# Reordering of the softmax block-transpose, second-norm statistics and first MLP column work across the attention loop's engines

A Trainium2 kernel in raw Bass, reviewed for correctness before it was run.

## The reference

~~~python
import numpy as np
import jax
import jax.numpy as jnp
def _softmax(x, axis=-1):
    return jax.nn.softmax(x, axis=axis)
def _gelu(x):
    return jax.nn.gelu(x, approximate=True)
def _silu(x):
    return jax.nn.silu(x)
def _sigmoid(x):
    return jax.nn.sigmoid(x)
def _layernorm(x, axis=-1, eps=1e-05):
    m = jnp.mean(x, axis=axis, keepdims=True)
    v = jnp.var(x, axis=axis, keepdims=True)
    return (x - m) / jnp.sqrt(v + eps)
def _scatter_add(tgt, idx, src, axis=0):
    return tgt.at[idx].add(src)
def _segment_sum(src, seg, n):
    return jax.ops.segment_sum(src, seg, n)
kernel_name = 'mk_cond_seq_d1_seqx_r4_b30a02'
def setup_inputs(seed: int=0):
    np.random.seed(seed)
    _w = jnp.asarray
    def _rec_inputs():
        import jax
        import jax.numpy as jnp
        _rk = jax.random.key(seed)
        x = 7.22e-05 + 1 * jax.random.normal(jax.random.fold_in(_rk, 1), (2, 1024, 256), jnp.float32)
        _lenS = 1024 - jax.random.randint(jax.random.fold_in(_rk, 7), (2,), 0, max(1, 1024 // 4) + 1, jnp.int32)
        _lenS2 = 1024 - jax.random.randint(jax.random.fold_in(_rk, 8), (2,), 0, max(1, 1024 // 4) + 1, jnp.int32)
        cond_1024 = 0.0061147 + 1.02565 * jax.random.normal(jax.random.fold_in(_rk, 11), (2, 256), jnp.float32)
        return (x, cond_1024)
    x, cond_1024 = _rec_inputs()
    def _L0_cond_setup():
        import jax, jax.numpy as jnp
        import numpy as np
        DIM = 256
        MLP_RATIO = 4
        EPS = 1e-06
        def rmsnorm(x, w):
            return x * jax.lax.rsqrt(jnp.mean(x * x, axis=-1, keepdims=True) + EPS) * w
        def film(x, cond, w, b):
            ss = cond @ w + b
            scale, shift = jnp.split(ss, 2, axis=-1)
            return x * (1.0 + scale[:, None, :]) + shift[:, None, :]
        key = jax.random.key(seed)
        ks = jax.random.split(key, 16)
        B, N, D = (4, 512, DIM)
        H = D * MLP_RATIO
        s = lambda fan_in: 1.0 / np.sqrt(fan_in)
        return {'x': jax.random.normal(ks[0], (B, N, D), jnp.float32), 'cond': jax.random.normal(ks[1], (B, D), jnp.float32), 'norm1_w': jnp.ones((D,), jnp.float32), 'film1_w': jax.random.normal(ks[2], (D, 2 * D), jnp.float32) * s(D), 'film1_b': jnp.zeros((2 * D,), jnp.float32), 'q_w': jax.random.normal(ks[3], (D, D), jnp.float32) * s(D), 'q_b': jnp.zeros((D,), jnp.float32), 'k_w': jax.random.normal(ks[4], (D, D), jnp.float32) * s(D), 'k_b': jnp.zeros((D,), jnp.float32), 'v_w': jax.random.normal(ks[5], (D, D), jnp.float32) * s(D), 'v_b': jnp.zeros((D,), jnp.float32), 'proj_w': jax.random.normal(ks[6], (D, D), jnp.float32) * s(D), 'proj_b': jnp.zeros((D,), jnp.float32), 'norm2_w': jnp.ones((D,), jnp.float32), 'film2_w': jax.random.normal(ks[7], (D, 2 * D), jnp.float32) * s(D), 'film2_b': jnp.zeros((2 * D,), jnp.float32), 'mlp_w1': jax.random.normal(ks[8], (D, H), jnp.float32) * s(D), 'mlp_b1': jnp.zeros((H,), jnp.float32), 'mlp_w2': jax.random.normal(ks[9], (H, D), jnp.float32) * s(H), 'mlp_b2': jnp.zeros((D,), jnp.float32)}
    _L0_cond_all = _L0_cond_setup()
    _L0_cond_in = {k: v for k, v in _L0_cond_all.items() if k in ('norm1_w', 'film1_w', 'film1_b', 'q_w', 'q_b', 'k_w', 'k_b', 'v_w', 'v_b', 'proj_w', 'proj_b', 'norm2_w', 'film2_w', 'film2_b', 'mlp_w1', 'mlp_b1', 'mlp_w2', 'mlp_b2')}
    del _L0_cond_all
    return {'x': x, 'cond_1024': cond_1024, 'L0_cond_norm1_w': _L0_cond_in['norm1_w'], 'L0_cond_film1_w': _L0_cond_in['film1_w'], 'L0_cond_film1_b': _L0_cond_in['film1_b'], 'L0_cond_q_w': _L0_cond_in['q_w'], 'L0_cond_q_b': _L0_cond_in['q_b'], 'L0_cond_k_w': _L0_cond_in['k_w'], 'L0_cond_k_b': _L0_cond_in['k_b'], 'L0_cond_v_w': _L0_cond_in['v_w'], 'L0_cond_v_b': _L0_cond_in['v_b'], 'L0_cond_proj_w': _L0_cond_in['proj_w'], 'L0_cond_proj_b': _L0_cond_in['proj_b'], 'L0_cond_norm2_w': _L0_cond_in['norm2_w'], 'L0_cond_film2_w': _L0_cond_in['film2_w'], 'L0_cond_film2_b': _L0_cond_in['film2_b'], 'L0_cond_mlp_w1': _L0_cond_in['mlp_w1'], 'L0_cond_mlp_b1': _L0_cond_in['mlp_b1'], 'L0_cond_mlp_w2': _L0_cond_in['mlp_w2'], 'L0_cond_mlp_b2': _L0_cond_in['mlp_b2']}
def reference(x, cond_1024, L0_cond_norm1_w, L0_cond_film1_w, L0_cond_film1_b, L0_cond_q_w, L0_cond_q_b, L0_cond_k_w, L0_cond_k_b, L0_cond_v_w, L0_cond_v_b, L0_cond_proj_w, L0_cond_proj_b, L0_cond_norm2_w, L0_cond_film2_w, L0_cond_film2_b, L0_cond_mlp_w1, L0_cond_mlp_b1, L0_cond_mlp_w2, L0_cond_mlp_b2):
    import jax
    import jax.numpy as jnp
    def _L0_cond_ref(x, cond, norm1_w, film1_w, film1_b, q_w, q_b, k_w, k_b, v_w, v_b, proj_w, proj_b, norm2_w, film2_w, film2_b, mlp_w1, mlp_b1, mlp_w2, mlp_b2):
        import jax, jax.numpy as jnp
        import numpy as np
        DIM = 256
        MLP_RATIO = 4
        EPS = 1e-06
        def rmsnorm(x, w):
            return x * jax.lax.rsqrt(jnp.mean(x * x, axis=-1, keepdims=True) + EPS) * w
        def film(x, cond, w, b):
            ss = cond @ w + b
            scale, shift = jnp.split(ss, 2, axis=-1)
            return x * (1.0 + scale[:, None, :]) + shift[:, None, :]
        B, N, D = x.shape
        x_in = x
        h = film(rmsnorm(x, norm1_w), cond, film1_w, film1_b)
        Q = h @ q_w + q_b
        K = h @ k_w + k_b
        V = h @ v_w + v_b
        scores = jnp.einsum('bnd,bmd->bnm', Q, K) * D ** (-0.5)
        attn = jax.nn.softmax(scores, axis=-1)
        out = jnp.einsum('bnm,bmd->bnd', attn, V)
        x = x_in + (out @ proj_w + proj_b)
        x_in = x
        h = film(rmsnorm(x, norm2_w), cond, film2_w, film2_b)
        h = jax.nn.gelu(h @ mlp_w1 + mlp_b1, approximate=False) @ mlp_w2 + mlp_b2
        return x_in + h
    x = _L0_cond_ref(x, cond_1024, L0_cond_norm1_w, L0_cond_film1_w, L0_cond_film1_b, L0_cond_q_w, L0_cond_q_b, L0_cond_k_w, L0_cond_k_b, L0_cond_v_w, L0_cond_v_b, L0_cond_proj_w, L0_cond_proj_b, L0_cond_norm2_w, L0_cond_film2_w, L0_cond_film2_b, L0_cond_mlp_w1, L0_cond_mlp_b1, L0_cond_mlp_w2, L0_cond_mlp_b2)
    return x
_drawn_inputs = setup_inputs
def setup_inputs(seed=0):
    import zlib
    import numpy as np
    out = dict(_drawn_inputs(seed))
    spreads = {'L0_cond_norm1_w': (1.0, 0.2),
     'L0_cond_film1_b': (0.0, 0.1),
     'L0_cond_q_b': (0.0, 0.1),
     'L0_cond_k_b': (0.0, 0.1),
     'L0_cond_v_b': (0.0, 0.1),
     'L0_cond_proj_b': (0.0, 0.1),
     'L0_cond_norm2_w': (1.0, 0.2),
     'L0_cond_film2_b': (0.0, 0.1),
     'L0_cond_mlp_b1': (0.0, 0.1),
     'L0_cond_mlp_b2': (0.0, 0.1)}
    factors = {}
    for name, (base, spread) in spreads.items():
        noise = np.random.default_rng([zlib.crc32(name.encode()), seed]).standard_normal(out[name].shape)
        drawn = base * np.exp(spread * noise) if base else spread * noise
        out[name] = jnp.asarray(drawn.astype(out[name].dtype))
    for name, factor in factors.items():
        out[name] = (out[name] * factor).astype(out[name].dtype)
    return out
~~~

## The kernel before

This version passed the check below.

~~~python
from contextlib import ExitStack
import concourse.bass as bass
from concourse import mybir
F32 = mybir.dt.float32
F32R = mybir.dt.float32r
ALU = mybir.AluOpType
ACT = mybir.ActivationFunctionType
AX_X = mybir.AxisListType.X
ds = bass.ds
P = 128
HI, LO = 0, 1
PASSES = [(LO, HI), (HI, LO), (HI, HI)]
EPS = 1e-6
NORM, FB, VB, B1 = (0, 8), (2, 10), 6, 14
NVEC = 22
def film_block_kernel(nc, x, vectors, rows, qk_weights, vp_weights, k_w, film1_wT, film2_wT, out_bias,
                      mlp_w1, mlp_w2, out):
    B, N, D = x.shape
    H = mlp_w1.shape[2]
    DT = D // P
    HT = H // P
    KT = N // P
    TILES = B * KT
    GT = 4
    GW = GT * P
    GROUPS = TILES // GT
    SCALE = float(D) ** -0.5
    LAG = 4
    EARLY = 4
    Q = 32
    QT = P // Q
    VW = D + 2
    assert (B, D, GROUPS, TILES % 2, GW) == (2, 256, 4, 0, 512)
    KW = D + 2
    ctx = ExitStack()
    with ctx:
        def sb(name, shape, dt=F32):
            return ctx.enter_context(nc.sbuf_tensor(name, shape, dt))
        def sem(name):
            return ctx.enter_context(nc.semaphore(name))
        psum = ctx.enter_context(nc.psum_tensor("psum", [P, 8, 512], F32))
        x_rows = sb("x_rows", [P, TILES, D])
        hT = sb("hT", [P, 2, DT, B * N], F32R)
        G_all = sb("G_all", [P, TILES, 2, DT, P], F32R)
        V_all = sb("V_all", [P, TILES, 2, D], F32R)
        w1 = sb("w1", [P, 2, DT, H], F32R)
        w2 = sb("w2", [P, 2, HT, D], F32R)
        raw = sb("raw", [P, DT * (3 * D + KW + 4 * D)])
        probs = sb("probs", [P, 2, N])
        probsT = sb("probsT", [P, 2, 2, KT, P], F32R)
        turned_even = sb("turned", [P, N])
        keys_first = sb("keys_first", [P, 2, QT, KT, Q])
        crossing = nc.dram_tensor("crossing", [TILES, P, N], F32)
        xn = sb("xn", [P, GT, D])
        h_full = sb("h_full", [P, DT, GW])
        ident = sb("ident", [P, P])
        vcol = sb("vcol", [P, NVEC])
        add_row = sb("add_row", [P, 2, D])
        coef = sb("coef", [P, 2, B, 2 * DT])
        film_sum = sb("film_sum", [P, 2, B, 2 * DT])
        small = sb("small", [P, 8])
        sumsq = sb("sumsq", [P, 2 * TILES])
        meansq = sb("meansq", [P, 2 * TILES])
        rstd = sb("rstd", [P, 2 * TILES])
        power = sb("power", [P, GT])
        key_term = sb("key_term", [P, TILES])
        row_max = sb("row_max", [P, TILES])
        exp_bias = sb("exp_bias", [P, TILES])
        row_sum = sb("row_sum", [P, TILES])
        row_inv = sb("row_inv", [P, TILES])
        at = [0]
        def weight(width):
            part = raw[:, at[0]:at[0] + DT * width]
            at[0] += DT * width
            return part.rearrange("p (t n) -> p t n", t=DT)
        qk_raw, wvT, wp = weight(D + KW), weight(D), weight(D)
        wqT, wkT = qk_raw[:, :, 0:D], qk_raw[:, :, D:]
        QK_END, VP_END = DT * (D + KW), at[0]
        film_wT = [weight(2 * D).rearrange("p t n -> p (t n)").rearrange("p (k d) -> p k d", d=D) for _ in range(2)]
        cond_rows = [keys_first[:, 0, :, :, :].rearrange("p a k n -> p (a k n)")[:, 0:B * D].rearrange(
            "p (r n) -> p r n", n=D), xn[:, 0:B, :]]
        turned = [turned_even[:, :], raw[:, VP_END:VP_END + N]]
        w1_raw, w2_raw = raw[:, 0:DT * H], raw[:, 0:HT * D]
        flat_probs = probs[:, :, :].rearrange("p a n -> p (a n)")
        bv_wide = flat_probs[:, 0:DT * P].rearrange("p (t n) -> p t n", t=DT)
        wk = flat_probs[:, 256:256 + DT * D].rearrange("p (t n) -> p t n", t=DT)
        bias_rows = flat_probs[:, 768:768 + 2 * D].rearrange("p (r n) -> p r n", n=D)
        gelu_full = flat_probs[:, 0:1024].rearrange("p (a n) -> p a n", a=2)
        gelu = G_all[:, :, :, :, :].rearrange("p t a d n -> p (t a d n)").rearrange(
            "p (m a n) -> p m a n", m=HT, a=2)
        flat_probsT = probsT[:, :, :, :, :].rearrange("p a s k n -> p (a s k n)")
        qk_w = flat_probsT[:, 0:2 * DT * D].rearrange("p (a t n) -> p a t n", a=2, t=DT)
        vp_w = flat_probsT[:, 2 * DT * D:2 * DT * (D + VW)].rearrange(
            "p (a t n) -> p a t n", a=2, t=DT)
        w1_flat = w1[:, :, :, :].rearrange("p a t n -> p a (t n)")
        w2_flat = w2[:, :, :, :].rearrange("p a t n -> p a (t n)")
        def bank(i, w=512):
            return psum[:, i, 0:w]
        vec_in, wvp_in, rows_in, w1_in = map(sem, ("vec_in", "wvp_in", "rows_in", "w1_in"))
        w2_in = [sem(f"w2_in{n}") for n in range(4)]
        wqk_in = [sem(f"wqk_in{e}") for e in range(DT)]
        film_in = [sem("film1_in"), sem("film2_in")]
        x_in = [sem(f"x_in{g}") for g in range(GROUPS)]
        x_half_in = sem("x_half_in")
        turned_out = sem("turned_out")
        keys_in = [sem("keys_in_even"), sem("keys_in_odd")]
        stored = sem("stored")
        zeroed, ident_ready, ones_ready = sem("zeroed"), sem("ident_ready"), sem("ones_ready")
        k_in, wide_in, film_sums = sem("k_in"), sem("wide_in"), sem("film_sums")
        shift_ready, coef_ready = sem("shift_ready"), sem("coef_ready")
        qk_done, qk_hi, qk_ready = sem("qk_done"), sem("qk_hi"), sem("qk_ready")
        vp_done, vp_hi, vp_ready = sem("vp_done"), sem("vp_hi"), sem("vp_ready")
        bias_ready = sem("bias_ready")
        wide_ready, addrow_done, addrow_ready = sem("wide_ready"), sem("addrow_done"), sem("addrow_ready")
        mlp_hi, mlp_ready = sem("mlp_hi"), sem("mlp_ready")
        sq_done, mean_done, rstd_done, xn_done = map(sem, ("sq_done", "mean_done", "rstd_done", "xn_done"))
        dve_sq_done = sem("dve_sq_done")
        xT_done, h_done, h_hi, h_ready = sem("xT_done"), sem("h_done"), sem("h_hi"), sem("h_ready")
        G_done, G_hi, G_ready = sem("G_done"), sem("G_hi"), sem("G_ready")
        V_done, V_hi, V_ready = sem("V_done"), sem("V_hi"), sem("V_ready")
        scores_done, max_done, exp_bias_ready = map(sem, ("scores_done", "max_done", "exp_bias_ready"))
        exp_done, blocks_turned, probsT_hi, probsT_ready = map(
            sem, ("exp_done", "blocks_turned", "probsT_hi", "probsT_ready"))
        inv_done, attn_done, residual_ready, rows_done = map(
            sem, ("inv_done", "attn_done", "residual_ready", "rows_done"))
        key_terms, bias2_added, bias_scaled = map(sem, ("key_terms", "bias2_added", "bias_scaled"))
        hidden_done, gelu_done, gelu_ready, mlp_done = map(
            sem, ("hidden_done", "gelu_done", "gelu_ready", "mlp_done"))
        x_v = x.rearrange("b (p t) n -> p b t n", t=KT)
        out_v = out.rearrange("b (p t) n -> p b t n", t=KT)
        block = ctx.enter_context(nc.Block())
        @block.sync
        def _(sp):
            def load(dst, src, done):
                sp.dma_start(dst, src).then_inc(done, 16)
            def load_x(g):
                b, t = divmod(g * GT, KT)
                load(x_rows[:, g * GT:(g + 1) * GT, :], x_v[:, b, t:t + GT, :], x_in[g])
            load(x_rows[:, 0:GT // 2, :], x_v[:, 0, 0:GT // 2, :], x_half_in)
            load(x_rows[:, GT // 2:GT, :], x_v[:, 0, GT // 2:GT, :], x_in[0])
            for e in range(DT):
                load(qk_raw[:, e, :], qk_weights[:, e, :], wqk_in[e])
            load(vcol[:, :], vectors, vec_in)
            load(cond_rows[0], rows[0:B, :].partition_broadcast(P), wide_in)
            load(film_wT[0], film1_wT, film_in[0])
            load(raw[:, QK_END:VP_END], vp_weights, wvp_in)
            load_x(1)
            load(wk, k_w, k_in)
            load(bias_rows[:, :, :], rows[B:B + 2, :].partition_broadcast(P), k_in)
            load(add_row[:, :, :], out_bias.partition_broadcast(P), rows_in)
            load_x(2)
            load_x(3)
            load(film_wT[1], film2_wT, film_in[1])
            sp.wait_ge(addrow_done, 1)
            load(w1_raw.rearrange("p (t n) -> p t n", t=DT), mlp_w1, w1_in)
            sp.wait_ge(coef_ready, B)
            sp.wait_ge(xT_done, GROUPS)
            load(cond_rows[1], rows[0:B, :].partition_broadcast(P), wide_in)
            for t in range(TILES):
                sp.wait_ge(blocks_turned, t + 1)
                sp.dma_start(crossing[t, :, :], turned[t % 2]).then_inc(turned_out, 16)
                if 5 <= t < 9:
                    sp.wait_ge(mlp_ready, t - 4)
                    load(w2_raw[:, (t - 5) * 512:(t - 4) * 512].rearrange("p (t n) -> p t n", n=D),
                         mlp_w2[:, (t - 5) * 2:(t - 4) * 2, :], w2_in[t - 5])
                sp.wait_ge(turned_out, 16 * (t + 1))
                if t >= 2:
                    sp.wait_ge(probsT_ready, t - 1)
                for q in range(QT):
                    sp.dma_start(
                        keys_first[q * Q:(q + 1) * Q, t % 2, :, :, :].rearrange("p a k n -> p a (k n)"),
                        crossing[t, :, q * KT * Q:(q + 1) * KT * Q].rearrange("(a p) n -> p a n", p=Q),
                    ).then_inc(keys_in[t % 2], 16)
            with sp.Fori(0, B) as b:
                for t in range(0, KT, 2):
                    sp.wait_ge(rows_done, b * KT + (TILES + t + 2))
                    sp.dma_start(out_v[:, ds(b, 1), t:t + 2, :].rearrange("p b t n -> p (b t) n"),
                                 x_rows[:, ds(b * KT + t, 2), :]).then_inc(stored, 16)
            sp.wait_ge(stored, 16 * TILES // 2)
        @block.gpsimd
        def _(pool):
            pool.memset(ident[:, :], 0.0).then_inc(zeroed, 1)
            pool.memset(power[:, :], -0.5).then_inc(ones_ready, 1)
            pool.wait_ge(zeroed, 1)
            pool.affine_select(out=ident[:, :], in_=ident[:, :], compare_op=ALU.not_equal, fill=1.0,
                               base=0, pattern=[[-1, P]], channel_multiplier=1).then_inc(ident_ready, 1)
            pool.wait_ge(ones_ready, 1)
            def inverse_rms(n):
                cols = ds(n * GT, GT)
                pool.wait_ge(sq_done, n + 1)
                if n < GROUPS:
                    pool.wait_ge(dve_sq_done, n + 1)
                pool.tensor_scalar(meansq[:, cols], sumsq[:, cols], 1.0 / D, EPS, ALU.mult, ALU.add
                                   ).then_inc(mean_done, 1)
                pool.wait_ge(mean_done, n + 1)
                pool.tensor_tensor(rstd[:, cols], meansq[:, cols], power[:, :], ALU.pow).then_inc(rstd_done, 1)
            def high_columns(n, g):
                for d in range(DT):
                    pool.wait_ge(h_done, n * DT + d + 1)
                    pool.tensor_scalar(hT[:, HI, d, g * GW:(g + 1) * GW], h_full[:, d, :], 1.0, 0.0, ALU.mult, ALU.add
                                       ).then_inc(h_hi, 1)
            def normed_rows(n, tiles):
                pool.wait_ge(rstd_done, n + 1)
                for j in tiles:
                    t = n * GT + j
                    pool.tensor_scalar(xn[:, j, :], x_rows[:, t, :], rstd[:, t:t + 1], 0.0, ALU.mult, ALU.add
                                       ).then_inc(xn_done, 1)
            inverse_rms(0)
            normed_rows(0, range(GT // 2, GT))
            pool.wait_ge(vec_in, 16)
            pool.wait_ge(ident_ready, 1)
            for d in range(DT):
                pool.tensor_scalar(bv_wide[:, d, :], ident[:, :], 0.0, vcol[:, VB + d:VB + d + 1], ALU.mult, ALU.add
                                   ).then_inc(wide_ready, 1)
            for g in range(1, GROUPS):
                if g > 1:
                    inverse_rms(g)
                high_columns(g - 1, g - 1)
                if g == 1:
                    inverse_rms(g)
                pool.wait_ge(xT_done, g)
                normed_rows(g, range(GT if g > 1 else GT - 1))
            high_columns(GROUPS - 1, GROUPS - 1)
            def split_weights(src, dst, chunk, first):
                s = slice(chunk * 512, chunk * 512 + 512)
                pool.tensor_scalar(dst[:, HI, s], src[:, s], 1.0, 0.0, ALU.mult, ALU.add).then_inc(mlp_hi, 1)
                pool.wait_ge(mlp_hi, first + chunk + 1)
                pool.tensor_tensor(dst[:, LO, s], src[:, s], dst[:, HI, s].bitcast(F32), ALU.subtract
                                   ).then_inc(mlp_ready, 1)
            def second_bias(t):
                row = x_rows[:, ds(t, 1), :].rearrange("p t n -> p (t n)")
                pool.tensor_tensor(row, row, add_row[:, 1, :], ALU.add).then_inc(bias2_added, 1)
            pool.wait_ge(addrow_ready, 1)
            pool.wait_ge(xn_done, TILES)
            for t in range(TILES):
                pool.wait_ge(probsT_ready, t + 1)
                pool.tensor_tensor(x_rows[:, t, :], x_rows[:, t, :], add_row[:, 0, :], ALU.add
                                   ).then_inc(residual_ready, 1)
                if t == 0:
                    pool.wait_ge(w1_in, 16)
                if t < 4:
                    split_weights(w1_raw, w1_flat, t, 0)
                if 6 <= t < 10:
                    pool.wait_ge(w2_in[t - 6], 16)
                    split_weights(w2_raw, w2_flat, t - 6, 4)
                if t == 8:
                    inverse_rms(GROUPS)
                if 10 <= t < 10 + GT:
                    pool.wait_ge(xn_done, TILES + GT)
                    second_bias(t - 10)
                if t == 11:
                    high_columns(GROUPS, 0)
            for g in range(1, GROUPS):
                inverse_rms(g + GROUPS)
                pool.wait_ge(xn_done, TILES + GT * (g + 1))
                for j in range(GT):
                    second_bias(g * GT + j)
                high_columns(g + GROUPS, g)
        @block.scalar
        def _(act):
            def squares(g, tiles=GT):
                act.wait_ge(x_in[g] if g > 0 else x_half_in, 16)
                for j in range(tiles):
                    t = g * GT + j
                    last = act.activation(V_all[:, t, 0, :], x_rows[:, t, :], ACT.Square,
                                          accum_out=sumsq[:, t:t + 1])
                last.then_inc(sq_done, 1)
            def columns(n, which, b, first=0):
                act.wait_ge(xT_done, n + 1)
                for d in range(DT):
                    act.activation(h_full[:, d, :], bank(first + d), ACT.Identity, bias=coef[:, which, b, DT + d],
                                   scale=coef[:, which, b, d]).then_inc(h_done, 1)
            def high_G(g):
                for d in range(DT):
                    act.wait_ge(G_done, DT * g + d + 1)
                    act.activation(G_all[:, g * GT:(g + 1) * GT, HI, d, :],
                                   bank(2 + d).rearrange("p (t n) -> p t n", t=GT), ACT.Identity,
                                   bias=small[:, d:d + 1]).then_inc(G_hi, 1)
            def high_V(g, tiles=range(GT)):
                for j in tiles:
                    act.wait_ge(V_done, GT * g + j + 1)
                    act.copy(V_all[:, g * GT + j, HI, :], bank(4 + j, D)).then_inc(V_hi, 1)
            squares(0, GT // 2)
            for i in range(DT):
                act.wait_ge(qk_done, i + 1)
                act.activation(qk_w[:, HI, i, :], bank(4 + i, D), ACT.Copy, scale=SCALE).then_inc(qk_hi, 1)
                act.activation(vp_w[:, HI, i, D:VW], bank(4 + i)[:, D:VW], ACT.Copy, scale=SCALE).then_inc(qk_hi, 1)
            act.wait_ge(coef_ready, 1)
            columns(0, 0, slice(0, 1))
            squares(1, GT // 2)
            act.wait_ge(vp_done, 1)
            act.copy(vp_w[:, HI, :, 0:D], bank(6).rearrange("p (t n) -> p t n", t=DT)).then_inc(vp_hi, 1)
            squares(2, GT // 2)
            act.wait_ge(bias_scaled, 1)
            high_G(0)
            for g in range(1, GROUPS):
                act.wait_ge(h_ready, DT * g)
                act.wait_ge(coef_ready, g // 2 + 1)
                columns(g, 0, slice(g // 2, g // 2 + 1))
                high_V(g - 1)
                if g == 1:
                    squares(3, GT // 2)
                high_G(g)
            def exp(t):
                parity = t % 2
                act.wait_ge(exp_bias_ready, t + 1)
                if t >= 2:
                    act.wait_ge(blocks_turned, t - 1)
                act.activation(probs[:, parity, :], psum[:, 2 * parity:2 * parity + 2, :].rearrange("p a n -> p (a n)"),
                               ACT.Exp, bias=exp_bias[:, t:t + 1], scale=1.0,
                               accum_out=row_sum[:, t:t + 1]).then_inc(exp_done, 1)
            def crossed_hi(t):
                act.wait_ge(keys_in[t % 2], 16 * QT * (t // 2 + 1))
                if t == 0:
                    act.wait_ge(V_done, TILES)
                if t >= 2:
                    act.wait_ge(attn_done, t - 1)
                act.copy(probsT[:, t % 2, HI, :, :].rearrange("p k (a n) -> p k a n", n=Q),
                         keys_first[:, t % 2, :, :, :].rearrange("p a k n -> p k a n")).then_inc(probsT_hi, 1)
            def squares_after(g, tiles=range(GT), place=lambda j: xn[:, j, :]):
                act.wait_ge(rows_done, g * GT + GT)
                act.wait_ge(xT_done, g + GROUPS)
                for j in tiles:
                    last = act.activation(place(j), x_rows[:, ds(g * GT + j, 1), :].rearrange("p t n -> p (t n)"),
                                          ACT.Square, accum_out=sumsq[:, ds(g * GT + (TILES + j), 1)])
                if GT - 1 in tiles:
                    last.then_inc(sq_done, 1)
            def columns_after(g, first=0):
                act.wait_ge(h_ready, g * DT + DT * GROUPS)
                columns(g + GROUPS, 1, ds(g // 2, 1), first)
            high_V(GROUPS - 1, range(2))
            for t in range(TILES):
                if t >= LAG - 1:
                    crossed_hi(t - LAG + 1)
                exp(t)
                if t == 0:
                    high_V(GROUPS - 1, range(2, GT))
                if 8 <= t < 8 + GT:
                    squares_after(0, (t - 8,), lambda j: h_full[:, 1, j * D:(j + 1) * D] if j < B else xn[:, j, :])
                if t == TILES - 2:
                    columns_after(0, 4)
            def gelu_tile(g, m, before):
                n = g * HT + m
                act.wait_ge(hidden_done, n + 1)
                if before or m >= 2:
                    act.wait_ge(gelu_ready, n - 1)
                elif m == 0:
                    act.wait_ge(blocks_turned, TILES - 1)
                for dst in (gelu_full[:, m % 2, :], gelu[:, m, HI, :]):
                    act.activation(dst, bank(2 + m % 2), ACT.Gelu, bias=vcol[:, B1 + m:B1 + m + 1]
                                   ).then_inc(gelu_done, 1)
            crossed_hi(TILES - 3)
            gelu_tile(0, 0, False)
            gelu_tile(0, 1, False)
            crossed_hi(TILES - 2)
            gelu_tile(0, 2, False)
            crossed_hi(TILES - 1)
            gelu_tile(0, 3, False)
            squares_after(1)
            def mlp(g, before, more):
                for m in range(0 if before else EARLY, HT):
                    gelu_tile(g, m, before)
                    if more and m == 0:
                        squares_after(g + 1)
                    if more and m == 5:
                        columns_after(g + 1)
            mlp(0, False, True)
            with act.Fori(1, GROUPS - 1) as g:
                mlp(g, True, True)
            mlp(GROUPS - 1, True, False)
        @block.vector
        def _(dve):
            def film_products(f, b, place, parts=range(2 * DT)):
                for k in parts:
                    dve.tensor_tensor_reduce(place(b * 2 * DT + k), film_wT[f][:, k, :], cond_rows[f][:, b, :], 1.0, 0.0,
                                             ALU.mult, ALU.add, film_sum[:, f, b, k:k + 1]).then_inc(film_sums, 1)
            def coefficients(f, b):
                n = f * B + b + 1
                dve.wait_ge(film_sums, 2 * DT * n)
                if n == 1:
                    dve.wait_ge(vec_in, 16)
                dve.tensor_tensor(coef[:, f, b, :], film_sum[:, f, b, :], vcol[:, FB[f]:FB[f] + 2 * DT], ALU.add
                                  ).then_inc(shift_ready, 1)
                dve.wait_ge(shift_ready, n)
                dve.scalar_tensor_tensor(out=coef[:, f, b, 0:DT], in0=coef[:, f, b, 0:DT], scalar=1.0,
                                         in1=vcol[:, NORM[f]:NORM[f] + DT], op0=ALU.add, op1=ALU.mult
                                         ).then_inc(coef_ready, 1)
            def normed_rows(n, t, tiles=range(GT)):
                dve.wait_ge(rstd_done, n + 1)
                for j in tiles:
                    dve.tensor_scalar(xn[:, j, :], x_rows[:, ds(t + j, 1), :].rearrange("p t n -> p (t n)"),
                                      rstd[:, ds(n * GT + j, 1)], None, ALU.mult).then_inc(xn_done, 1)
            def squares(g):
                dve.wait_ge(x_in[g], 16)
                for t in range(g * GT + GT // 2, (g + 1) * GT):
                    last = dve.tensor_tensor_reduce(V_all[:, t, 0, :], x_rows[:, t, :], x_rows[:, t, :], 1.0, 0.0,
                                                    ALU.mult, ALU.add, sumsq[:, t:t + 1])
                last.then_inc(dve_sq_done, 1)
            def low_columns(n, tokens):
                for d in range(DT):
                    dve.wait_ge(h_hi, n * DT + (d + 1))
                    dve.tensor_tensor(hT[:, LO, d, tokens], h_full[:, d, :], hT[:, HI, d, tokens].bitcast(F32),
                                      ALU.subtract).then_inc(h_ready, 1)
            def g_place(part):
                return lambda n: G_all[:, n, part, :, :].rearrange("p t n -> p (t n)")
            squares(0)
            normed_rows(0, 0, range(GT // 2))
            dve.wait_ge(wide_in, 16)
            dve.wait_ge(film_in[0], 16)
            film_products(0, 0, g_place(LO))
            coefficients(0, 0)
            for i in range(DT):
                dve.wait_ge(qk_hi, 2 * i + 2)
                for w, cols in ((qk_w[:, :, i, :], slice(0, D)), (vp_w[:, :, i, D:VW], slice(D, VW))):
                    dve.scalar_tensor_tensor(out=w[:, LO, :], in0=bank(4 + i)[:, cols], scalar=SCALE,
                                             in1=w[:, HI, :].bitcast(F32), op0=ALU.mult, op1=ALU.subtract
                                             ).then_inc(qk_ready, 1)
            squares(1)
            low_columns(0, slice(0, GW))
            dve.wait_ge(k_in, 32)
            bq, bk = bias_rows[:, 0, :], bias_rows[:, 1, :]
            for n, (a, b) in enumerate([(wk[:, j, :], bq) for j in range(DT)] + [(bk, bq)]):
                dve.tensor_tensor_reduce(g_place(HI)(n), a, b, 1.0, 0.0,
                                         ALU.mult, ALU.add, small[:, n:n + 1]).then_inc(bias_ready, 1)
            dve.wait_ge(vp_hi, 1)
            dve.tensor_tensor(vp_w[:, LO, :, 0:D], bank(6).rearrange("p (t n) -> p t n", t=DT),
                              vp_w[:, HI, :, 0:D].bitcast(F32), ALU.subtract).then_inc(vp_ready, 1)
            dve.wait_ge(xT_done, 1)
            normed_rows(1, GT, range(GT - 1, GT))
            dve.wait_ge(addrow_done, 1)
            dve.wait_ge(rows_in, 16)
            dve.tensor_tensor(add_row[:, 0, :], bank(7, D), add_row[:, 0, :], ALU.add).then_inc(addrow_ready, 1)
            dve.wait_ge(bias_ready, DT + 1)
            dve.tensor_scalar(small[:, 0:DT + 1], small[:, 0:DT + 1], SCALE, None, ALU.mult).then_inc(bias_scaled, 1)
            dve.wait_ge(bias_scaled, 1)
            def low_G(g):
                for d in range(DT):
                    dve.wait_ge(G_hi, DT * g + d + 1)
                    dve.scalar_tensor_tensor(out=G_all[:, g * GT:(g + 1) * GT, LO, d, :],
                                             in0=bank(2 + d).rearrange("p (t n) -> p t n", t=GT),
                                             scalar=small[:, d:d + 1],
                                             in1=G_all[:, g * GT:(g + 1) * GT, HI, d, :].bitcast(F32),
                                             op0=ALU.add, op1=ALU.subtract).then_inc(G_ready, 1)
            def low_V(g, tiles=range(GT)):
                for j in tiles:
                    t = g * GT + j
                    dve.wait_ge(V_hi, t + 1)
                    dve.tensor_tensor(V_all[:, t, LO, :], bank(4 + j, D), V_all[:, t, HI, :].bitcast(F32),
                                      ALU.subtract).then_inc(V_ready, 1)
            def group_terms(g):
                dve.tensor_scalar(key_term[:, g * GT:(g + 1) * GT], psum[:, 4:8, D:D + 1].rearrange("p a n -> p (a n)"),
                                  small[:, 2:3], None, ALU.add).then_inc(key_terms, 1)
            def late_place(n):
                return V_all[:, TILES - GT + n % GT, LO, :]
            film_products(0, 1, late_place)
            coefficients(0, 1)
            squares(2)
            low_G(0)
            for g in range(1, GROUPS):
                low_columns(g, slice(g * GW, (g + 1) * GW))
                low_V(g - 1)
                group_terms(g - 1)
                if g == 1:
                    squares(3)
                low_G(g)
            def row_maximum(t):
                col, parity = slice(t, t + 1), t % 2
                dve.wait_ge(scores_done, t + 1)
                dve.reduce_max(row_max[:, col], psum[:, 2 * parity:2 * parity + 2, :].rearrange("p a n -> p (a n)"),
                               AX_X, negate=True).then_inc(max_done, 1)
                dve.wait_ge(max_done, t + 1)
                dve.tensor_scalar(exp_bias[:, col], row_max[:, col], key_term[:, col], key_term[:, col],
                                  ALU.subtract, ALU.add).then_inc(exp_bias_ready, 1)
            def turn_blocks(t):
                dve.wait_ge(exp_done, t + 1)
                if t >= 2:
                    dve.wait_ge(turned_out, 16 * (t - 1))
                dve.transpose(turned[t % 2].rearrange("p (q k n) -> p k q n", q=QT, k=KT),
                              probs[:, t % 2, :].rearrange("p (k q n) -> p k q n", k=KT, q=QT)
                              ).then_inc(blocks_turned, 1)
            def crossed_lo(t):
                dve.wait_ge(probsT_hi, t + 1)
                hi, lo = (probsT[:, t % 2, part, :, :].rearrange("p k (a n) -> p k a n", n=Q) for part in (HI, LO))
                dve.tensor_tensor(lo, keys_first[:, t % 2, :, :, :].rearrange("p a k n -> p k a n"),
                                  hi.bitcast(F32), ALU.subtract).then_inc(probsT_ready, 1)
            def add_attention(t):
                col = slice(t, t + 1)
                dve.wait_ge(attn_done, t + 1)
                dve.reciprocal(row_inv[:, col], row_sum[:, col]).then_inc(inv_done, 1)
                dve.wait_ge(inv_done, t + 1)
                dve.wait_ge(residual_ready, t + 1)
                dve.scalar_tensor_tensor(out=x_rows[:, t, :], in0=bank(6 + t % 2, D), scalar=row_inv[:, col],
                                         in1=x_rows[:, t, :], op0=ALU.mult, op1=ALU.add).then_inc(rows_done, 1)
            for t in range(TILES):
                row_maximum(t)
                if t == 0:
                    low_V(GROUPS - 1, range(2))
                    turn_blocks(0)
                    low_V(GROUPS - 1, range(2, GT))
                    group_terms(GROUPS - 1)
                if t >= LAG - 1:
                    crossed_lo(t - LAG + 1)
                if t >= 2:
                    turn_blocks(t - 1)
                if t >= LAG:
                    add_attention(t - LAG)
                if 2 <= t < 2 + 2 * DT * B:
                    b, k = divmod(t - 2, 2 * DT)
                    if t == 2:
                        dve.wait_ge(film_in[1], 16)
                        dve.wait_ge(wide_in, 32)
                    film_products(1, b, lambda n: h_full[:, 0, 0:D], (k,))
                    if k == 2 * DT - 1:
                        coefficients(1, b)
                if t == TILES - 4:
                    normed_rows(GROUPS, 0)
            turn_blocks(TILES - 1)
            low_columns(GROUPS, slice(0, GW))
            crossed_lo(TILES - 3)
            add_attention(TILES - 4)
            def gelu_low(g, m):
                n = g * HT + m
                dve.wait_ge(gelu_done, n * 2 + 2)
                dve.tensor_tensor(gelu[:, m, LO, :], gelu_full[:, m % 2, :], gelu[:, m, HI, :].bitcast(F32),
                                  ALU.subtract).then_inc(gelu_ready, 1)
            gelu_low(0, 0)
            gelu_low(0, 1)
            crossed_lo(TILES - 2)
            add_attention(TILES - 3)
            gelu_low(0, 2)
            crossed_lo(TILES - 1)
            add_attention(TILES - 2)
            gelu_low(0, 3)
            add_attention(TILES - 1)
            normed_rows(GROUPS + 1, GT)
            def finished_rows(g):
                for j in range(GT):
                    dve.wait_ge(mlp_done, g * GT + (j + 1))
                    dve.wait_ge(bias2_added, g * GT + (j + 1))
                    row = x_rows[:, ds(g * GT + j, 1), :].rearrange("p t n -> p (t n)")
                    dve.tensor_tensor(row, bank(4 + j, D), row, ALU.add).then_inc(rows_done, 1)
            def mlp(g, before, more):
                for m in range(0 if before else EARLY, HT):
                    gelu_low(g, m)
                    if before and m == 0:
                        finished_rows(g - 1)
                    if more and m == 2:
                        normed_rows(g + (GROUPS + 1), g * GT + GT)
                    if more and m == 6:
                        low_columns(g + (GROUPS + 1), ds(g * GW + GW, GW))
            mlp(0, False, True)
            with dve.Fori(1, GROUPS - 1) as g:
                mlp(g, True, True)
            mlp(GROUPS - 1, True, False)
            finished_rows(GROUPS - 1)
        @block.tensor
        def _(pe):
            def transpose_rows(n, first=0):
                pe.wait_ge(xn_done, n * GT + GT)
                for d in range(DT):
                    for j in range(GT):
                        last = pe.transpose(bank(first + d)[:, j * P:(j + 1) * P], xn[:, j, d * P:(d + 1) * P], ident[:, :])
                last.then_inc(xT_done, 1)
            def split_matmul(dst, stationary, moving, tiles):
                n = len(tiles) * len(PASSES)
                for a, b in PASSES:
                    for k in tiles:
                        n -= 1
                        last = pe.matmul(dst, stationary(a, k), moving(b, k),
                                         start=(n == len(tiles) * len(PASSES) - 1), stop=(n == 0))
                return last
            def project_g(g):
                if g > 0:
                    pe.wait_ge(G_ready, DT * g)
                s = slice(g * GW, (g + 1) * GW)
                pe.wait_ge(h_hi, DT * (g + 1))
                for j in range(DT):
                    for k in range(DT):
                        pe.matmul(bank(2 + j), qk_w[:, LO, k, j * P:(j + 1) * P], hT[:, HI, k, s],
                                  start=(k == 0), stop=False)
                pe.wait_ge(h_ready, DT * (g + 1))
                for j in range(DT):
                    for part in (LO, HI):
                        for k in range(DT):
                            last = pe.matmul(bank(2 + j), qk_w[:, HI, k, j * P:(j + 1) * P], hT[:, part, k, s],
                                             start=False, stop=(part == HI and k == DT - 1))
                    last.then_inc(G_done, 1)
            def project_v(g):
                for j in range(GT):
                    if g > 0:
                        pe.wait_ge(V_ready, GT * (g - 1) + j + 1)
                        if j == 0:
                            pe.wait_ge(key_terms, g)
                    t = g * GT + j
                    split_matmul(bank(4 + j, VW), lambda a, k: hT[:, a, k, t * P:(t + 1) * P],
                                 lambda b, k: vp_w[:, b, k, :], range(DT)).then_inc(V_done, 1)
            for e in range(DT):
                pe.wait_ge(wqk_in[e], 16)
                for i in range(DT):
                    last = pe.matmul(bank(4 + i, KW), wqT[:, e, i * P:(i + 1) * P], wkT[:, e, :],
                                     start=(e == 0), stop=(e == DT - 1))
                    if e == DT - 1:
                        last.then_inc(qk_done, 1)
            pe.wait_ge(ident_ready, 1)
            transpose_rows(0)
            pe.wait_ge(wvp_in, 16)
            for i in range(DT):
                for e in range(DT):
                    last = pe.matmul(bank(6)[:, i * D:(i + 1) * D], wvT[:, e, i * P:(i + 1) * P], wp[:, e, :],
                                     start=(e == 0), stop=(e == DT - 1))
            last.then_inc(vp_done, 1)
            pe.wait_ge(wide_ready, DT)
            for e in range(DT):
                last = pe.matmul(bank(7, D), bv_wide[:, e, :], wp[:, e, :], start=(e == 0), stop=(e == DT - 1))
            last.then_inc(addrow_done, 1)
            def scores(t):
                if t >= 2:
                    pe.wait_ge(exp_done, t - 1)
                for half in range(2):
                    keys = slice(t // KT * N + half * 512, t // KT * N + half * 512 + 512)
                    last = split_matmul(bank(2 * (t % 2) + half), lambda a, k: G_all[:, t, a, k, :],
                                        lambda s, k: hT[:, s, k, keys], range(DT))
                last.then_inc(scores_done, 1)
            def attention(t):
                pe.wait_ge(probsT_ready, t + 1)
                if t == 0:
                    pe.wait_ge(key_terms, GROUPS)
                    pe.wait_ge(V_ready, TILES)
                if t >= 2:
                    pe.wait_ge(rows_done, t - 1)
                n = 0
                for k in range(KT):
                    for a, s in PASSES:
                        last = pe.matmul(bank(6 + t % 2, D), probsT[:, t % 2, a, k, :], V_all[:, t // KT * KT + k, s, :],
                                         start=(n == 0), stop=(n == KT * len(PASSES) - 1))
                        n += 1
                last.then_inc(attn_done, 1)
            pe.wait_ge(qk_ready, 2 * DT)
            for g in range(GROUPS):
                project_g(g)
                if g + 1 < GROUPS:
                    pe.wait_ge(h_done, DT * (g + 1))
                    transpose_rows(g + 1)
                else:
                    pe.wait_ge(h_done, DT * GROUPS)
                    scores(0)
                if g == 0:
                    pe.wait_ge(vp_ready, 1)
                    pe.wait_ge(addrow_ready, 1)
                project_v(g)
            pe.wait_ge(G_ready, DT * GROUPS)
            scores(1)
            for t in range(2, TILES):
                scores(t)
                if t >= LAG:
                    attention(t - LAG)
                if t == TILES - 3:
                    transpose_rows(GROUPS, 4)
            def hidden(g, m, before=True):
                n = g * HT + m
                if before:
                    pe.wait_ge(gelu_done, n * 2 - 2)
                split_matmul(bank(2 + m % 2), lambda a, k: w1[:, a, k, m * P:(m + 1) * P],
                             lambda b, k: hT[:, b, k, ds(g * GW, GW)], range(DT)).then_inc(hidden_done, 1)
            def project_hidden(g, m, before=True):
                pe.wait_ge(gelu_ready, g * HT + (m + 1))
                for j in range(GT):
                    if m == 0 and (before or j >= 2):
                        pe.wait_ge(rows_done, g * GT + (TILES - GT + j + 1))
                    for n, (a, b) in enumerate(PASSES):
                        last = pe.matmul(bank(4 + j, D), gelu[:, m, a, j * P:(j + 1) * P], w2[:, b, m, :],
                                         start=(m == 0 and n == 0), stop=(m == HT - 1 and n == len(PASSES) - 1))
                    if m == HT - 1:
                        last.then_inc(mlp_done, 1)
            def mlp(g, before, more):
                for m in range(HT):
                    if before or m >= EARLY:
                        if m == 0:
                            pe.wait_ge(h_ready, g * DT + DT * (GROUPS + 1))
                        hidden(g, m)
                    if more and m == 4:
                        transpose_rows(g + (GROUPS + 1))
                    if m >= 2:
                        project_hidden(g, m - 2, before)
                    elif before:
                        project_hidden(g - 1, HT - 2 + m)
            attention(TILES - 4)
            pe.wait_ge(mlp_ready, 8)
            pe.wait_ge(h_ready, DT * (GROUPS + 1))
            hidden(0, 0, False)
            hidden(0, 1, False)
            attention(TILES - 3)
            hidden(0, 2)
            hidden(0, 3)
            attention(TILES - 2)
            attention(TILES - 1)
            mlp(0, False, True)
            with pe.Fori(1, GROUPS - 1) as g:
                mlp(g, True, True)
            mlp(GROUPS - 1, True, False)
            for m in (HT - 2, HT - 1):
                project_hidden(GROUPS - 1, m)
def laid_out(x, cond_1024, **w):
    import numpy as np
    w = {k.removeprefix("L0_cond_"): np.asarray(v) for k, v in w.items()}
    def by_partition(a):
        return np.ascontiguousarray(a.reshape(-1, P, a.shape[1]).transpose(1, 0, 2))
    def side_by_side(*arrays):
        return np.ascontiguousarray(np.concatenate([by_partition(a).reshape(P, -1) for a in arrays], axis=1))
    wk_bk = np.concatenate([w["k_w"].T, w["k_b"].reshape(-1, 1), w["k_b"].reshape(-1, 1)], axis=1)
    vectors = [w[n] for n in ("norm1_w", "film1_b", "v_b", "norm2_w", "film2_b", "mlp_b1")]
    vectors = np.concatenate([v.reshape(-1, P) for v in vectors], axis=0)
    return {
        "x": np.ascontiguousarray(x),
        "vectors": np.ascontiguousarray(vectors.T),
        "rows": np.concatenate([np.asarray(cond_1024), w["q_b"][None], w["k_b"][None]], axis=0),
        "qk_weights": by_partition(np.concatenate([w["q_w"].T, wk_bk], axis=1)),
        "vp_weights": side_by_side(w["v_w"].T, w["proj_w"]),
        "k_w": by_partition(w["k_w"]),
        "film1_wT": by_partition(w["film1_w"].T),
        "film2_wT": by_partition(w["film2_w"].T),
        "out_bias": np.stack([w["proj_b"], w["mlp_b2"]]),
        "mlp_w1": by_partition(w["mlp_w1"]),
        "mlp_w2": by_partition(w["mlp_w2"]),
    }
def kernel(**inputs):
    import concourse.bacc as _bacc
    from concourse import mybir as _mybir
    from concourse.bass_utils import run_bass_kernel_spmd as _run
    nc = _bacc.Bacc("TRN2", target_bir_lowering=False, num_devices=1)
    arrays, args = {}, []
    for name, a in laid_out(**inputs).items():
        arrays[f"in_{name}_dram"] = a
        args.append(nc.dram_tensor(f"in_{name}_dram", a.shape, _mybir.dt.from_np(a.dtype), kind="ExternalInput").ap())
    shape = arrays["in_x_dram"].shape
    args.append(nc.dram_tensor("out_0_dram", shape, _mybir.dt.float32, kind="ExternalOutput").ap())
    film_block_kernel(nc, *args)
    r = _run(nc, [arrays], core_ids=[0])
    return r.results[0]["out_0_dram"]
~~~

## The change

The change tightens the schedule of the attention loop and the hand-over to the MLP. From tile 1 on, each tile's probability blocks are turned on VectorE in the tile's own iteration instead of one iteration later (after the loop for tile 15), so its DRAM crossing starts earlier. The second RMS norm of the first token group is brought forward: ScalarE takes its squares two tiles at a time, GpSimd computes the inverse RMS two tiles sooner, and VectorE normalises in two halves. The low columns of that group are written before the last block turn, so TensorE gets an explicit wait on the exponentials before it reuses their PSUM banks.

~~~diff
--- before.py
+++ after.py
@@ -242,9 +242,9 @@
                     split_weights(w1_raw, w1_flat, t, 0)
                 if 6 <= t < 10:
                     pool.wait_ge(w2_in[t - 6], 16)
                     split_weights(w2_raw, w2_flat, t - 6, 4)
-                if t == 8:
+                if t == 6:
                     inverse_rms(GROUPS)
                 if 10 <= t < 10 + GT:
                     pool.wait_ge(xn_done, TILES + GT)
                     second_bias(t - 10)
@@ -334,10 +334,11 @@
                     crossed_hi(t - LAG + 1)
                 exp(t)
                 if t == 0:
                     high_V(GROUPS - 1, range(2, GT))
-                if 8 <= t < 8 + GT:
-                    squares_after(0, (t - 8,), lambda j: h_full[:, 1, j * D:(j + 1) * D] if j < B else xn[:, j, :])
+                if t in (8, 9):
+                    squares_after(0, (2 * t - 16, 2 * t - 15),
+                                  lambda j: h_full[:, 1, j * D:(j + 1) * D] if j < B else xn[:, j, :])
                 if t == TILES - 2:
                     columns_after(0, 4)
             def gelu_tile(g, m, before):
                 n = g * HT + m
@@ -499,10 +500,10 @@
                     low_V(GROUPS - 1, range(2, GT))
                     group_terms(GROUPS - 1)
                 if t >= LAG - 1:
                     crossed_lo(t - LAG + 1)
-                if t >= 2:
-                    turn_blocks(t - 1)
+                if 1 <= t < LAG:
+                    turn_blocks(t)
                 if t >= LAG:
                     add_attention(t - LAG)
                 if 2 <= t < 2 + 2 * DT * B:
                     b, k = divmod(t - 2, 2 * DT)
@@ -511,12 +512,14 @@
                         dve.wait_ge(wide_in, 32)
                     film_products(1, b, lambda n: h_full[:, 0, 0:D], (k,))
                     if k == 2 * DT - 1:
                         coefficients(1, b)
-                if t == TILES - 4:
-                    normed_rows(GROUPS, 0)
-            turn_blocks(TILES - 1)
-            low_columns(GROUPS, slice(0, GW))
+                if t in (TILES - 5, TILES - 4):
+                    normed_rows(GROUPS, 0, range(2) if t == TILES - 5 else range(2, GT))
+                if t == TILES - 1:
+                    low_columns(GROUPS, slice(0, GW))
+                if t >= LAG:
+                    turn_blocks(t)
             crossed_lo(TILES - 3)
             add_attention(TILES - 4)
             def gelu_low(g, m):
                 n = g * HT + m
@@ -686,8 +689,9 @@
                         project_hidden(g - 1, HT - 2 + m)
             attention(TILES - 4)
             pe.wait_ge(mlp_ready, 8)
             pe.wait_ge(h_ready, DT * (GROUPS + 1))
+            pe.wait_ge(exp_done, TILES)
             hidden(0, 0, False)
             hidden(0, 1, False)
             attention(TILES - 3)
             hidden(0, 2)
~~~

## The check

The check is the build for the chip, then a run in the instruction-level simulator with its race detector on. The run must end, and the outputs must be finite and agree with the reference within bounds. The ways it can end:

A. it passes
B. a data race: two accesses to the same memory (SBUF, PSUM or DRAM) that nothing orders, a PSUM bank conflict among them
C. a semaphore race: a wait that different increments can meet, or an increment or clear that is not ordered with a wait and can change what the wait sees
D. deadlock or hang: instructions wait on each other for ever, whether the build finds the cycle, the simulator stops, or the run times out
E. NaN or inf turns up in an output or on the way
F. wrong values: finite, but they differ from the reference by more than the check allows
G. a read of memory that was never written or still holds another tile's data, or an access out of bounds
H. the build refuses the kernel: no space, an operand or instruction that the hardware rules do not allow, or a check of the builder such as low-precision accumulation
I. the chip stops the program with an error

## The review, before the run

The arithmetic is unchanged. The risks are waits that can now form a cycle, and orderings that used to follow from the old VectorE sequence.

**PSUM banks 2 and 3 (least trusted).** `scores(15)` writes banks 2 and 3, which `row_maximum(15)` and `exp(15)` read. `hidden(0, 0, False)` and `hidden(0, 1, False)` then overwrite them. Before, `low_columns(GROUPS, ...)` followed `turn_blocks(15)`, so `h_ready >= 10` implied `exp_done >= 16`. Now `low_columns` comes first and that implication is gone. The new `pe.wait_ge(exp_done, TILES)` restores it. `exp_done` rises once per tile, so 16 means `exp(15)` is done. `exp(15)` itself waited on `exp_bias_ready`, so the VectorE read is covered too. Banks 0 and 1, reused by `transpose_rows(5)`, are covered by the same wait.

**Other users of that implication.** `gelu_full` is `flat_probs[:, 0:1024]`, exactly parity 0 (tile 14). `gelu_tile` waits for `blocks_turned` 15, which is `turn_blocks(14)`. Parity 1 is not reused.

**`turn_blocks` count and buffers.** Tile 0 is turned at t=0, tiles 1–3 in the middle of their iterations, and 4–15 at the end. That is sixteen turns, in order. `turn_blocks(t)` needs `exp_done` t+1, and `exp(t)` needs `row_maximum(t)`, which is earlier in the same iteration. `turned[t % 2]` is guarded by `turned_out` 16*(t-1), and sync keeps only one store in flight. `turned[1]` lies over `film_wT[0]`, whose last reads end before the loop at the `film_sums` wait in `coefficients(0, 1)`.

**Cycle through sync.** Storing tile t-2 needs sync iteration t-3 finished, hence `probsT_ready` t-4. That is `crossed_lo(t-5)` in VectorE iteration t-2, before `turn_blocks(t)`. No cycle.

**GpSimd `inverse_rms(GROUPS)` at t=6.** It waits for `sq_done` 5, which ScalarE gives at t=9 because 3 is in (2, 3).
- ScalarE t=9 needs `attn_done` 5 and `row_maximum(9)`.
- VectorE needs only `residual_ready` 5 to finish t=8; GpSimd gave that at its t=4.
- `residual_ready` 7 is raised before the blocking wait, and 8 is first needed at VectorE t=11.
- The w2 loads wait on `mlp_ready` 1–4, which come from GpSimd t<4.

**`normed_rows` at t=11 and 12.** `rstd_done` 5 is reachable as above. `xn[:, 0:2]` doubles as `cond_rows[1]`; its last read is at t=9, closed by the `film_sums` 16 wait. `xn[:, 2:4]` is ScalarE's scratch at t=9, ordered through `sq_done` and `rstd_done`. `xn_done` goes from 16 to 18 to 20, and both TensorE and `second_bias` wait for 20.

**Paired squares.** The indices are (0,1) and (2,3). `rows_done >= 4` covers all four rows. Scratch `h_full[:, 1, :]` is disjoint from the film scratch `h_full[:, 0, 0:D]`, and old readers of `h_full` are ordered by `rows_done`.

**`low_columns` at t=15.** It needs `h_hi` 10 from GpSimd t=11, which needs `probsT_ready` 12 (VectorE t=14) and `h_done` 10 (ScalarE t=14). The latter needs `xT_done` 5 (TensorE t=13), hence `xn_done` 20 (VectorE t=12). Nothing depends on `turn_blocks(15)`. The overwritten `hT` tokens 0–511 serve keys of tiles 0–7 only, long finished.

**After the loop.** `exp(15)` needs `blocks_turned` 14 and `crossed_hi(12)`, which needs `attn_done` 11. Both come before TensorE's new wait. `attention(13)` needs `rows_done` 12, given at VectorE t=15. Tile 15's crossing needs `blocks_turned` 16 and `probsT_ready` 14, both reachable.

**Uninitialised reads, shapes, space.** No new tensors, shapes or dtypes. `sumsq` columns 16–19 are all written before `sq_done` 5.

Chances: A 93%, B 3%, C 0.5%, D 2%, E 0.3%, F 0.7%, G 0.2%, H 0.2%, I 0.1%.

Forecast: A

## The result

The version passed the check. It also gave the right result on a Trainium2 chip.

## An earlier try

An earlier version of this change failed with a data race:

~~~text
PsumBankConflict: PSUM bank conflict (core 0): PE WRITE(psum) and the earlier Activation READ(psum) both use PSUM bank 2, partitions 0-31, and nothing orders them: the earlier instruction is Activation instruction #80 and engine PE is only synchronized with Activation instructions through #79. Two engines may not access one 2048-byte PSUM bank within the same 32-partition quadrant at the same time, reads included and whether or not their bytes overlap (here partitions 0-127 on Activation and 0-127 on PE): the bank is one single-ported RAM per partition and the hardware does not arbitrate. On trn2 the NEFF runs to completion and NRT reports TRAINIUM_NC_ERROR_TYPE_PSUM_COLLISION (NRT_EXEC_COMPLETED_WITH_ERR, code 1004), a colliding read can return corrupted data and a colliding Activation or DVE write is mostly dropped; measured for every pairing of a PE write, an Activation read or write and a DVE read or write in one block, clean across quadrants and across banks. Order the two with a semaphore wait, or put them on different banks. (neuron-cc's scheduler fences such pairs, in a pass concourse does not run; Tile serializes the accesses to each PSUM bank.)
[cut]
~~~

From that version to this one:

~~~diff
--- before.py
+++ after.py
@@ -690,6 +690,7 @@
             attention(TILES - 4)
             pe.wait_ge(mlp_ready, 8)
             pe.wait_ge(h_ready, DT * (GROUPS + 1))
+            pe.wait_ge(exp_done, TILES)
             hidden(0, 0, False)
             hidden(0, 1, False)
             attention(TILES - 3)
~~~

## Which parts matter

Each of these was run through the same check:

- the change without its part at lines 246 to 246 (from `if t == 8:`) of the kernel before: passed the check
- the change without its part at lines 338 to 339 (from `if 8 <= t < 8 + GT:`) of the kernel before: passed the check
- the change without its part at lines 690 to 690 (from `hidden(0, 0, False)`) of the kernel before: failed with a data race ("PsumBankConflict: PSUM bank conflict (core 0): PE WRITE(psum) and the earlier Activation READ(psum) both use PSUM bank 2, partitions 0-31, and nothing orders them: the earlier instruction is Activation instruction #80 and engine PE is only synchronized with Activation instructions through #79. Two engines may not access one 2048-byte PSUM bank within the same 32-partition quadrant at the same time, reads included and whether or not their bytes overlap (here partitions 0-127 on Activation and 0-127 on PE): the bank is one single-ported RAM per partition a")

## Why

The change holds because the ordering on `exp(15)` that it removed is put back by an explicit wait, and its other moves stay inside orderings the code already had.

**PSUM banks 2 and 3.** `exp(15)` has parity 1 and reads banks 2 and 3. `hidden(0, 0, False)` then writes bank 2 and `hidden(0, 1, False)` bank 3. In the kernel before, `turn_blocks(TILES - 1)`, which waits on `exp_done`, stood ahead of `low_columns(GROUPS, slice(0, GW))`. The PE's wait on `h_ready` therefore covered `exp(15)`. In the new order `low_columns` comes first.

Without the new line, the PE's last tie to ScalarE is `crossed_hi(12)`, reached through the `probsT_ready` wait of `attention(12)`. That copy stands immediately before `exp(15)`. Counting ScalarE's activations and copies from one:
- 43 come before the tile loop;
- 3 fall in trip 0;
- 32 fall in trips 1 to 14: 14 exponentials, 12 copies, 4 squares and 2 columns.

So `crossed_hi(12)` is the 79th and `exp(15)` the 80th. This fits the tool's "Activation instruction #80" and "only synchronized with Activation instructions through #79": the ordering was one instruction short.

`pe.wait_ge(exp_done, TILES)` closes the gap, since `exp_done` rises once per tile. Two runs, of the same code, decide this. The earlier try, which differs only by that line, failed with `PsumBankConflict`, and so did the change with the line left out.

**The new wait cannot lock.** `scores(15)` and every attention product that `exp(15)` depends on stand ahead of the wait in PE order. `exp(15)` also needs `blocks_turned` at 14, which `turn_blocks(13)` gives at the end of VectorE's trip 13. A count of `TILES + 1` would never be met (not run).

**`probs` reused as `gelu_full`.** `gelu_full` lies over `probs` parity 0, last used by tile 14. `act.wait_ge(blocks_turned, TILES - 1)` means tile 14 has been turned, and the turns still run in tile order.

**Earlier statistics.** GpSimd raises `residual_ready` to 7 and splits its weights before `inverse_rms(GROUPS)` blocks at t=6. `sq_done` 5 comes at ScalarE trip 9. VectorE first needs `residual_ready` 8 at trip 11. Leaving out the GpSimd move passed. Leaving out the paired squares also passed; `sq_done` 5 then comes at ScalarE trip 11, after an `exp(11)` that, of VectorE's trip 11, needs only the `row_maximum(11)` opening it. Neither move is therefore tied to the other.

**`xn` reused.** `xn[:, 0:2]` holds `cond_rows[1]` until the film products end at trip 9, and `coefficients(1, 1)` waits for `film_sums` 16. Normalising starts at trip 11. Moving it into trip 9 ahead of that trip's film product would overwrite a live condition row (not run).

**Not settled.** No run left out the VectorE moves of `turn_blocks`, `low_columns` or `normed_rows` one by one. That these are safe rests on reading and on the whole version passing. No timing is shown.

## On a chip

This version also gave the right result on a Trainium2 chip, so the check's verdict and the chip agree here. For the version without the wait, the Trainium skill's page on PSUM says the hardware does not arbitrate such a collision, and that near the edge of the overlap a read can return wrong data without the error. One correct chip run would therefore not have proved that order safe; no chip run of that version is shown.

## The review in hindsight

The forecast was right, and the deciding step was the first one: "Now `low_columns` comes first and that implication is gone." It saw that `h_ready` used to carry the order on `exp(15)`, checked that `exp_done` counts one per tile, and accepted the new wait. The earlier try and the left-out run, which are the same code, both show that bank 2 needs this line.

One sentence is right but says less than it could. "Banks 0 and 1, reused by `transpose_rows(5)`, are covered by the same wait" is true, but the wait is not needed there. `h_done` 10 comes from ScalarE's trip 14, after `exp(14)`, so `h_ready` already ordered those banks. The review also did not say how far the PE was still synchronised with ScalarE without the wait. Tracing `probsT_ready` 13 back to `crossed_hi(12)` would have shown it to be one instruction short.

## What to carry to other kernels

When instructions on one engine are reordered, list every wait on other engines that was safe only because of the old order, and ask what each semaphore still proves. Here `h_ready` stopped implying `exp_done`, and a PSUM bank shared by two other engines lost its only guard against the ScalarE read. Trace the remaining chain to the last instruction it covers; falling short by one is enough for a bank conflict. Restore the lost order with a direct wait on the reader's own semaphore, placed ahead of the overwrite and after whatever the waiting engine must issue for that reader to run, and check the count it waits for.
